# A change to a kernel

A Trainium2 kernel in raw Bass for eight cores. Each change is traced through the code before it is run; then its result is given, and at the end why.

## The inputs

From the reference program:

~~~python
kernel_name = 'mk_hybrid_d1_jaxref_1024_637ef4'
~~~

The reference program's inputs, by name, type and shape, before any split over the cores:

~~~text
L0_attn_a_x: float32 [4, 8192, 1024]
L0_attn_a_W_proj: float32 [4096, 1024]
L0_attn_a_A: float32 [1, 1, 1024]
L0_attn_a_Bp: float32 [1, 1024, 1]
L0_attn_a_D: float32 [1]
L0_attn_a_W_delta: float32 [1024, 1024]
L0_attn_a_b_delta: float32 [1024]
L0_attn_b_Wq: float32 [1024, 1024]
L0_attn_b_bq: float32 [1024]
L0_attn_b_Wk: float32 [1024, 1024]
L0_attn_b_bk: float32 [1024]
L0_attn_b_Wv: float32 [1024, 1024]
L0_attn_b_bv: float32 [1024]
L0_ffn_W: float32 [1024, 1024]
L0_ffn_b: float32 [1024]
L0_ffn_lora_down: float32 [4, 100]
L0_ffn_lora_up: float32 [50, 4]
L0_ffn_down_aux: float32 [100, 1024]
L0_ffn_up_aux: float32 [1024, 50]
~~~

## The kernel

This version passes the check below. Parts that the changes do not touch are left out, as marked.

~~~python
from contextlib import ExitStack
import numpy as np
import ml_dtypes
import concourse.bass as bass
import concourse.mybir as mybir
from concourse.bass_utils import run_bass_kernel_spmd
F32 = mybir.dt.float32
BF16 = mybir.dt.bfloat16
AX = mybir.AxisListType.X
AF = mybir.ActivationFunctionType
ALU = mybir.AluOpType
NT = 64
NQ = 32
KR = 4
NS = KR * NQ
LAST = (KR - 1) * NQ
EPS = 1e-5
ISQ = 1.0 / 32.0
NXN = 12
FOLD_AT = {2: 1, 3: 3, 4: 3, 5: 3, 6: 3, 7: 3}
def folds_before(g):
    return sum(n for k, n in FOLD_AT.items() if k < g)
CHUNK = (0, 2, 1, 3)
def chunk_piece(r, q):
    if r == 0:
        return q - 14 if 14 <= q < 30 else None
    a, b = q * 10 // 16, (q + 1) * 10 // 16
    return a if b > a and a < 16 else None
class Arena:
    def __init__(self, nc, at):
        self.nc, self.at = nc, at
    def new(self, name, shape, dt):
        size = int(np.prod(shape[1:])) * (2 if dt == BF16 else 4)
        t = self.nc.alloc_sbuf_tensor_at(name, shape, dt, offset=self.at)
        self.at += (size + 31) // 32 * 32
        return t
def landed(e, sems, i):
    n = len(sems)
    e.wait_ge(sems[i % n], 16 * (i // n + 1))
def out_rows(h):
    return np.concatenate([np.arange(128 * i + 64 * h, 128 * i + 64 * h + 64) for i in range(NT)])
def build():
    nc = bass.Bass("TRN2", target_bir_lowering=False)
    def dram_in(n, s, dt=F32):
        return nc.dram_tensor(n, s, dt, kind="ExternalInput").ap()
    def scratch(n, s, dt=F32):
        return nc.dram_tensor(n, s, dt, kind="Internal").ap()
# ... lines 48 to 54 left out
    rows_d = dram_in("rows", [5, 1024])
# ... lines 56 to 61 left out
    out_d = nc.dram_tensor("out", [4096, 1024], F32, kind="ExternalOutput").ap()
# ... lines 63 to 95 left out
    bf_bc = base.new("bf_bc", [128, 1024], F32)
# ... lines 97 to 100 left out
    A1_bc = z1.new("A1_bc", [128, 1024], F32)
    bd_bc = z1.new("bd_bc", [128, 1024], F32)
# ... lines 103 to 106 left out
    R2 = z2.new("R2", [128, 1024], F32)
    BC = z2.new("BC", [128, 1024], F32)
# ... lines 109 to 112 left out
    st = Arena(nc, stage_at)
    stg = [st.new(f"stg{p}", [128, 1024], F32) for p in range(3)]
    prod = nc.alloc_sbuf_tensor_at("prod", [128, 3712], F32, offset=stage_at)
    xn_at = p1.at
# ... lines 117 to 136 left out
    D_ = [p2.new(f"dl{p}", [128, 1024], F32) for p in range(2)]
    p2_at, p2.at = p2.at, xn_at
    s2 = Arena(nc, stage_at)
    E_ = [s2.new(f"ea{p}", [128, 1024], F32) for p in range(2)]
# ... lines 141 to 145 left out
    x2 = [p2.new(f"x2_{p}", [128, 1024], F32) for p in range(2)]
    xn3b = [p2.new(f"xn3b{p}", [128, 1024], BF16) for p in range(2)]
    assert p2.at <= wc_at, (p2.at, wc_at)
    p2b = Arena(nc, p2_at)
    xn2b = p2b.new("xn2b", [128, 1024], BF16)
    xn2T = [p2b.new(f"xn2T{p}", [128, 8, 128], BF16) for p in range(2)]
    sq3 = p2b.new("sq3", [128, 1024], BF16)
    Cs = p2b.new("Cs", [128, 1024], F32)
    assert p2b.at <= xn_at
    p2c = Arena(nc, wc_at)
    Wq = p2c.new("Wq", [128, 8, 1024], BF16)
    Wk = p2c.new("Wk", [128, 8, 1024], BF16)
    M = nc.alloc_sbuf_tensor_at("M", [128, 8, 1024], BF16, offset=zone1)
    qa = Arena(nc, zone1 + 16384)
    qo0 = qa.new("qo0", [128, 4, 8, 128], BF16)
    xqT = [qa.new(f"xqT{p}", [128, 8, 512], BF16) for p in range(2)]
    qo = [qo0, qa.new("qo1", [128, 4, 8, 128], BF16)]
    bkB = qa.new("bkB", [128, 8, 128], BF16)
    ch = [Arena(nc, zone2), Arena(nc, zone1)]
    KT = [ch[p].new(f"KT{p}", [128, 16, 8, 128], BF16) for p in range(2)]
    V = [ch[p].new(f"V{p}", [128, 16, 1024], BF16) for p in range(2)]
# ... lines 167 to 169 left out
    P = [at.new(f"P{p}", [128, 2048], BF16) for p in range(2)]
    PT = [at.new(f"PT{p}", [128, 16, 128], BF16) for p in range(2)]
    bv_bc = at.new("bv_bc", [128, 1024], F32)
    zs = [at.new(f"zs{p}", [128, 1024], F32) for p in range(2)]
    zl = [at.new(f"zl{p}", [128, 1024], F32) for p in range(2)]
    xo = [nc.alloc_sbuf_tensor_at(f"xo{p}", [128, 1024], BF16, offset=at.at - 8192 + p * 2048) for p in range(2)]
    c2b = nc.alloc_sbuf_tensor_at("c2b", [128, 1024], F32, offset=at.at - 4096)
    junk2 = at.new("junk2", [128, 1024], BF16)
    lr = Arena(nc, zone2)
    WvT = lr.new("WvT", [128, 8, 1024], BF16)
    x2l = [lr.new(f"x2l{p}", [128, 1024], F32) for p in range(2)]
    x3 = [lr.new(f"x3_{p}", [128, 1024], F32) for p in range(2)]
# ... lines 182 to 184 left out
    znT = [lr.new(f"znT{p}", [128, 8, 128], BF16) for p in range(2)]
# ... lines 186 to 188 left out
    END = max(at.at, over1, p2c.at)
    assert END <= 229368, (END, at.at, over1, p2c.at)
    def banks(*named):
        with ExitStack() as st:
            return [st.enter_context(nc.psum_tensor(n, [128, 512 * k], F32)) for n, k in named]
# ... lines 194 to 200 left out
    PS, PV, EP = banks(("PS", 4), ("PV", 2), ("EP", 2))
    S = nc.alloc_semaphore
    def ring(n, k):
        return [S(f"{n}{p}") for p in range(k)]
    cb_ld, cf_ld, row_ld, eps_v = S("cb_ld"), S("cf_ld"), S("row_ld"), S("eps_v")
    lora_ld = S("lora_ld")
    stg_ld = ring("stg_ld", 3)
    stg_p = S("stg_p")
# ... lines 209 to 211 left out
    bs1_v, mv1_v, r1_s, nm1_v, xn1_s = S("bs1_v"), S("mv1_v"), S("r1_s"), S("nm1_v"), S("xn1_s")
    g02_mm, g35_mm = S("g02_mm"), S("g35_mm")
    ra_mm, rb_mm, rc_mm, ra_v, rb_v, rc_v = (S(n) for n in ("ra_mm", "rb_mm", "rc_mm", "ra_v", "rb_v", "rc_v"))
    f_mm, f_cp, r1a_s = S("f_mm"), S("f_cp"), S("r1a_s")
# ... lines 216 to 221 left out
    y_mm, c_mm, cs_v, x1_v, x1b_p = S("y_mm"), S("c_mm"), S("cs_v"), S("x1_v"), S("x1b_p")
# ... lines 223 to 235 left out
    qT_ld = ring("qT_ld", 3)
    s_mm, mx_v, mm_v, nbk_v, nb_v, al_s, ex_s, l_v = (S(n) for n in (
        "s_mm", "mx_v", "mm_v", "nbk_v", "nb_v", "al_s", "ex_s", "l_v"))
    rl_v, alp_v = S("rl_v"), S("alp_v")
    PT_ld = ring("PT_ld", 2)
    pv_mm, z_v = S("pv_mm"), S("z_v")
    z_st, zl_ld = ring("z_st", 2), ring("zl_ld", 2)
    zp_p, znT_ld = S("zp_p"), ring("znT_ld", 2)
    wv_mm, x2l_ld, x2b_p, x3_v = S("wv_mm"), ring("x2l_ld", 2), S("x2b_p"), S("x3_v")
    bs4_v, mv4_v, r4a_s, r4b_s, nm4_v, xn4_s = (S(n) for n in ("bs4_v", "mv4_v", "r4a_s", "r4b_s", "nm4_v", "xn4_s"))
    xn4T_ld = ring("xn4T_ld", 2)
    x3f_p, f2_mm, ot_v = S("x3f_p"), S("f2_mm"), S("ot_v")
    o_st = ring("o_st", 2)
    def product(t, out, lhs, rhs, sem):
        for h in range(2):
            for k in range(8):
                ins = t.matmul(out[:, h * 512:(h + 1) * 512], lhs(k), rhs(k, h), start=(k == 0), stop=(k == 7))
        ins.then_inc(sem, 1)
    def halves(w):
        return lambda k, h: w[:, k, h * 512:(h + 1) * 512]
    def ffn_out(q):
        return EP[:, :] if q < NQ - 5 else PS[:, 0:1024]
    def tensor_lora_down(t):
        t.wait_ge(lora_ld, 64)
        for h in range(2):
            ins = t.matmul(LoA[0:4, h * 512:(h + 1) * 512], ldT[:, :], da_sb[:, h * 512:(h + 1) * 512],
                           start=True, stop=True)
        ins.then_inc(lora_mm, 1)
    def tensor_lora_up(t):
        t.wait_ge(lora_cp, 1)
        for h in range(2):
            ins = t.matmul(LoB[0:50, h * 512:(h + 1) * 512], luT[:, :], t1[:, h * 512:(h + 1) * 512],
                           start=True, stop=True)
        ins.then_inc(lora_mm, 1)
    def tensor_lora_block(t, m):
        lo_ps = (LoA, LoB)[m % 2]
        t.wait_ge(lora_cp, 2)
        if m >= 2 and m % 2 == 0:
            t.wait_ge(lora_cp, 2 + m // 2)
        if m >= 2 and m % 2 == 1:
            t.wait_ge(lora_v, m // 2)
        for h in range(2):
            ins = t.matmul(lo_ps[:, h * 512:(h + 1) * 512], t2[:, m * 128:(m + 1) * 128],
                           uaT[:, h * 512:(h + 1) * 512], start=True, stop=True)
        ins.then_inc(lora_mm, 1)
    def tensor_pass1(t):
        t.wait_ge(cb_ld, 16)
        fold = 0
        def block(ps, c0, n, i, row, col, first, last):
            xn = xn1[i % NXN]
            return t.matmul(ps[:, c0:c0 + n], xn[:, row * 128:(row + 1) * 128], xn[:, col * 128:col * 128 + n],
                            start=first, stop=last)
        def rows_0_1(i):
            t.wait_ge(xn1_s, i + 1)
            xn = xn1[i % NXN]
            block(G0, 0, 512, i, 0, 0, i == 0, i == NT - 1)
            block(G1, 0, 512, i, 0, 4, i == 0, i == NT - 1)
            block(G2, 0, 512, i, 1, 1, i == 0, i == NT - 1)
            t.matmul(Srow[0:2, :], half0, xn[:, 0:512], start=(i == 0), stop=False)
            return t.matmul(Srow[0:2, :], half1, xn[:, 512:1024], start=False, stop=(i == NT - 1))
        def rows_2_4(i):
            block(G3, 0, 512, i, 2, 2, i == 0, i == NT - 1)
            block(G4, 0, 512, i, 3, 3, i == 0, i == NT - 1)
            return block(G5, 0, 512, i, 4, 4, i == 0, i == NT - 1)
        def rotating(g, parts, sem):
            for row, col, c0, n in parts:
                for i in range(8 * g, 8 * g + 8):
                    ins = block(rot, c0, n, i, row, col, i == 8 * g, i == 8 * g + 7)
            ins.then_inc(sem, 1)
        def fold_half(u):
            m, h = u // 2, u % 2
            if u == 0:
                t.wait_ge(stg_p, 16)
            for k in range(8):
                ins = t.matmul(rot[:, :], Wp0[:, k, m * 128:(m + 1) * 128], WdT[:, k, h * 512:(h + 1) * 512],
                               start=(k == 0), stop=(k == 7))
            ins.then_inc(f_mm, 1)
        for g in range(8):
            nf = FOLD_AT.get(g, 0)
# ... lines 315 to 365 left out
    def column_sum(t):
        t.wait_ge(srow_cp, 1)
        t.wait_ge(cf_ld, 16)
        for j in range(4):
            ins = t.matmul(Srow[:, 2 * j:2 * j + 2], s_row[:, j * 128:(j + 1) * 128], sel2, start=True, stop=True)
        ins.then_inc(scol_mm, 1)
    def tensor_sums(t):
        t.wait_ge(shl_v, 2)
        t.wait_ge(row_v, 1)
        t.wait_ge(prod_v, 3)
        for h in range(2):
            for j, s_ in enumerate((s_hi, s_lo)):
                for k in range(8):
                    ins = t.matmul(PCs[:, h * 512:(h + 1) * 512], s_[:, k, :], WcT[:, k, h * 512:(h + 1) * 512],
                                   start=(j == 0 and k == 0), stop=(j == 1 and k == 7))
        ins.then_inc(cs_mm, 1)
    PRODS = []
# ... lines 383 to 403 left out
    def tensor_delta(t, i):
        landed(t, xnT_ld, i)
        if i == 0:
            t.wait_ge(prod_v, 5)
            t.wait_ge(row_v, 5)
            t.wait_ge(f_cp, 16)
        elif i == 1:
            t.wait_ge(zb_v, 1)
        else:
            t.wait_ge(cs_v, i - 1)
        product(t, PZ, lambda k: xnT[i % 5][:, k, :], halves(W_dd), z_mm)
    def tensor_total(t, i):
        t.wait_ge(g_v, i + 1)
        t.wait_ge(zb_v, min(i + 2, NT))
        for h in range(2):
            ins = t.matmul(PZ[:, h * 512:(h + 1) * 512], ones_b, g_[i % 2][:, h * 512:(h + 1) * 512],
                           start=True, stop=True)
        ins.then_inc(c_mm, 1)
    def tensor_y(t, i):
        if i == 0:
            t.wait_ge(stg_p, 48)
            t.wait_ge(rc_v, 8)
            t.wait_ge(prod_v, 6)
# ... lines 427 to 438 left out
    def tensor_ffn(t, i):
        landed(t, xn2T_ld, i)
        if i == 0:
            t.wait_ge(r2_v, 1)
        else:
            t.wait_ge(x2_v, i)
        product(t, PF, lambda k: xn2T[i % 2][:, k, :], halves(W_eff), ff_mm)
# ... lines 446 to 453 left out
        elif u in (10, 11):
# ... lines 455 to 499 left out
    def queries(t, v, ps):
        j, e = v // 8, v % 8
        if e == 0:
            t.wait_ge(xqT_ld[j % 2], 64 * (j // 2 + 1))
        for k in range(8):
            ins = t.matmul(ps, M[:, k, e * 128:(e + 1) * 128], xqT[j % 2][:, k, :], start=(k == 0), stop=(k == 7))
        ins.then_inc(q_mm, 1)
    def tensor_attention(t):
        def scores(m):
            r, q = m // NQ, m % NQ
            if m < 3:
                t.wait_ge(q_cp, 8)
                lhs = qo[0][:, m, :, :]
            else:
                landed(t, qT_ld, m - 3)
                lhs = qT[m % 3]
            if q == 0:
                t.wait_ge(KT_ld[r % 2], 256 * (r // 2 + 1))
            if m == 0:
                t.wait_ge(c2_v, 1)
                t.wait_ge(s0_v, 1)
                t.wait_ge(ccol_v, 2)
            else:
                t.wait_ge(ex_s, m)
            for b in range(4):
                for c in range(8):
                    ins = t.matmul(PS[:, b * 512:(b + 1) * 512], lhs[:, c, :],
                                   KT[r % 2][:, 4 * b:4 * b + 4, c, :], start=(c == 0), stop=(c == 7))
                ins.then_inc(s_mm, 1)
        def values(n):
            r, q = n // NQ, n % NQ
            landed(t, PT_ld, n)
            if q == 0:
                t.wait_ge(V_ld[r % 2], 256 * (r // 2 + 1))
            if n == 0:
                t.wait_ge(q_cp, 8)
            else:
                t.wait_ge(z_v, n)
            for j in range(16):
                for h in range(2):
                    ins = t.matmul(PV[:, h * 512:(h + 1) * 512], PT[n % 2][:, j, :],
                                   V[r % 2][:, j, h * 512:(h + 1) * 512], start=(j == 0), stop=(j == 15))
            ins.then_inc(pv_mm, 1)
        def project(q):
            landed(t, znT_ld, q)
            if q == 0:
                t.wait_ge(wv_ld, 128)
            if q >= 2:
                t.wait_ge(ot_v, min(q - 1, NQ - 5))
                t.wait_ge(x3_v, q)
            elif q == 1:
                t.wait_ge(x3_v, 1)
            product(t, EP, lambda k: znT[q % 2][:, k, :], halves(WvT), wv_mm)
        def ffn(q):
            landed(t, xn4T_ld, q)
            if q < NQ - 5:
                t.wait_ge(x3_v, q + 2)
            else:
                t.wait_ge(ex_s, NS)
            if q > 0:
                t.wait_ge(ot_v, q)
            product(t, ffn_out(q), lambda k: xn4T[q % 2][:, k, :], halves(W_eff), f2_mm)
        for n in range(-2, NS + 3):
            if n + 2 < NS:
                scores(n + 2)
            if n < 12:
                for v in range(16 + 4 * n, 20 + 4 * n):
                    if v < 10:
                        t.wait_ge(q_cp, 8)
                    else:
                        t.wait_ge(q_cp, v - 1)
                    queries(t, v, EP[:, (v % 2) * 512:(v % 2) * 512 + 512])
            if n - 3 >= LAST:
                ffn(n - 3 - LAST)
            if 0 <= n < NS:
                values(n)
            if LAST <= n - 1 < NS:
                project(n - 1 - LAST)
    def stats(v, src, st, bs_v, done, out, out_v):
        v.bn_stats(st[:, 0:6], src[:, 0:512]).then_inc(bs_v, 1)
        v.bn_stats(st[:, 6:12], src[:, 512:1024]).then_inc(bs_v, 1)
        v.wait_ge(bs_v, done)
        v.bn_aggr(out, st[:, :]).then_inc(out_v, 1)
    def vector_pass1(v):
        v.memset(s_eps[:, :], EPS).then_inc(eps_v, 1)
        v.memset(rp[:, :, :], 0.0).then_inc(eps_v, 1)
        def add_rot(g, j, mm, sem):
            v.wait_ge(mm, g + 1)
            if g == 0:
                v.tensor_copy(racc[:, j, :], rot[:, :]).then_inc(sem, 1)
            else:
                v.wait_ge(sem, g)
                v.tensor_add(racc[:, j, :], racc[:, j, :], rot[:, :]).then_inc(sem, 1)
        for b in range(NT // 2):
            for i in (2 * b, 2 * b + 1):
                landed(v, x_ld, i)
                stats(v, xr[i % 6], bst[i % 4], bs1_v, 2 * i + 2, mv1[:, i, :], mv1_v)
            if b >= 4 and b % 4 == 0:
                add_rot(b // 4 - 1, 0, ra_mm, ra_v)
            if b >= 5 and b % 4 == 1:
                add_rot(b // 4 - 1, 1, rb_mm, rb_v)
            if b >= 6 and b % 4 == 2:
                add_rot(b // 4 - 1, 2, rc_mm, rc_v)
            v.wait_ge(r1_s, 2 * b + 2)
            v.scalar_tensor_tensor(nm1[:, 2 * b:2 * b + 2], mv1[:, 2 * b:2 * b + 2, 0], -1.0, r1[:, 2 * b:2 * b + 2],
                                   ALU.mult, ALU.mult).then_inc(nm1_v, 2)
            if b == 3:
                for m in (1, 3, 5, 7):
                    v.wait_ge(lora_mm, 3 + m)
                    v.tensor_copy(W_eff[:, m, :], LoB[:, :]).then_inc(lora_v, 1)
        def row_part(j, src, a, b, n):
            v.wait_ge(row_v, j)
            v.scalar_tensor_tensor(junk1[:, 0:n], src, 1.0, WcN[:, a, b * 128:b * 128 + n], ALU.mult, ALU.mult,
                                   accum_out=rp[:, a, ROWS_OF[a]:ROWS_OF[a] + 1]).then_inc(row_v, 1)
            ROWS_OF[a] += 1
        def product_part(j, src, a):
            at_, first, n = PRODS[j]
            v.tensor_mul(prod[:, at_:at_ + n], src, WcT[:, a, first:first + n]).then_inc(prod_v, 1)
        ROWS_OF = [0] * 8
        v.wait_ge(stg_p, 48)
        v.wait_ge(g02_mm, 1)
        v.wait_ge(eps_v, 2)
        add_rot(7, 0, ra_mm, ra_v)
        product_part(0, G0[:, :], 0)
        product_part(1, G1[:, :], 0)
        product_part(2, G2[:, 128:512], 1)
        row_part(0, G2[:, :], 1, 1, 512)
        v.wait_ge(scol_mm, 1)
        v.tensor_copy(scol[:, 0:4], Srow[:, 0:8:2]).then_inc(scol_v, 1)
        v.tensor_copy(scol[:, 4:8], Srow[:, 1:8:2]).then_inc(scol_v, 1)
        v.wait_ge(scol_v, 2)
        v.tensor_copy(s_hi[:, :, :], scol[:, :].to_broadcast([128, 8, 128])).then_inc(shl_v, 1)
        v.wait_ge(shl_v, 1)
        v.tensor_sub(s_lo[:, :, :], scol[:, :].to_broadcast([128, 8, 128]), s_hi[:, :, :]).then_inc(shl_v, 1)
        add_rot(7, 1, rb_mm, rb_v)
        row_part(1, G0[:, 128:512], 0, 1, 384)
# ... lines 636 to 663 left out
    def vector_tables(v):
        v.wait_ge(row_ld, 80)
        v.wait_ge(cs_mm, 1)
        v.tensor_mul(BCp[:, :], BC[:, :], PCs[:, :]).then_inc(bc_v, 1)
        v.wait_ge(uc_mm, 1)
        v.tensor_mul(R2[:, :], R2[:, :], PU[:, :]).then_inc(r2_v, 1)
    def vector_pass2(v):
        def x2_add(i):
            v.wait_ge(ff_mm, i + 1)
            v.wait_ge(x1b_p, i + 1)
            if i >= 2:
                if i - 2 < NT:
                    landed(v, x2_st, i - 2)
                v.wait_ge(xn3_s, i - 1)
            m = mv3[i % 2]
            v.scalar_tensor_tensor(x2[i % 2][:, :], PF[:, :], 1.0, x1b[i % 2][:, :], ALU.mult, ALU.add,
                                   accum_out=m[:, 0:1]).then_inc(x2_v, 1)
        def mean3(i):
            m = mv3[i % 2]
            v.wait_ge(x2_v, i + 1)
            v.scalar_tensor_tensor(m[:, 4:5], m[:, 0:1], -1.0 / 1048576.0, m[:, 0:1], ALU.mult,
                                   ALU.mult).then_inc(m3_v, 1)
            v.wait_ge(m3_v, i + 1)
            v.tensor_scalar_add(m[:, 4:5], m[:, 4:5], EPS).then_inc(e3_v, 1)
        def scaled(i):
            v.wait_ge(dl_s, i + 1)
            if i == 0:
                v.wait_ge(bc_v, 1)
            if i >= 2:
                v.wait_ge(y_mm, i - 1)
                v.wait_ge(c_mm, i - 1)
            v.tensor_mul(g_[i % 2][:, :], D_[i % 2][:, :], BCp[:, :]).then_inc(g_v, 1)
        def x1_add(i):
            v.wait_ge(y_mm, i + 1)
            v.wait_ge(u_p, i + 1)
            if i >= 2:
                v.wait_ge(xn2_s, i - 1)
                v.wait_ge(x1b_p, i - 1)
            v.tensor_add(x1[i % 2][:, :], PY[:, :], E_[i % 2][:, :]).then_inc(x1_v, 1)
        def running(i):
            landed(v, x_ld, NT + i)
            if i == 0:
                v.tensor_copy(u1b[:, :], xr[(NT + i) % 6][:, :]).then_inc(u1_v, 1)
            else:
                v.wait_ge(cs_v, i)
                v.wait_ge(u_p, i)
                v.tensor_add(u1b[:, :], Cs[:, :], xr[(NT + i) % 6][:, :]).then_inc(u1_v, 1)
        def carry(i):
            v.wait_ge(c_mm, i + 1)
            if i == 0:
                v.tensor_copy(Cs[:, :], PZ[:, :]).then_inc(cs_v, 1)
            else:
                v.tensor_add(Cs[:, :], Cs[:, :], PZ[:, :]).then_inc(cs_v, 1)
        def stats2(i):
            v.wait_ge(x1_v, i + 1)
            stats(v, x1[i % 2], bst[2 + i % 2], bs2_v, 2 * i + 2, mv2[i % 2][:, 0:2], mv2_v)
        def delta_in(i):
            v.wait_ge(z_mm, i + 1)
            if i >= 2:
                v.wait_ge(da_p, i - 1)
            v.tensor_add(D_[i % 2][:, :], PZ[:, :], bd_bc[:, :]).then_inc(zb_v, 1)
        def prepare_qk():
            v.tensor_copy(bqh[:, :, 0], bqT).then_inc(bq_v, 1)
            v.wait_ge(bq_v, 1)
            v.tensor_sub(bqh[:, :, 1], bqT, bqh[:, :, 0]).then_inc(bq_v, 1)
            v.tensor_mul(dotb[:, 0:8], bqT, bkT).then_inc(dot_v, 1)
            v.wait_ge(dot_v, 1)
            v.reduce_sum(dotb[:, 8:9], dotb[:, 0:8], AX).then_inc(dot_v, 1)
# ... lines 732 to 752 left out
    def vector_queries(v):
        v.tensor_copy(bkB[:, :, :], bkT.to_broadcast([128, 8, 128])).then_inc(bk_v, 1)
        v.wait_ge(c_done, 1)
        v.tensor_copy(c_col[:, :], Pc[:, 0:16:2]).then_inc(ccol_v, 1)
        v.wait_ge(ccol_v, 1)
        v.tensor_add(c_col[:, :], c_col[:, :], Pc[:, 1:16:2]).then_inc(ccol_v, 1)
        v.wait_ge(c2_done, 1)
        v.tensor_copy(c2b[:, :], Pc2[:, :]).then_inc(c2_v, 1)
        v.wait_ge(s0_mm, 1)
        v.tensor_scalar_mul(dotb[:, 9:10], Ps0[:, 0:1], ISQ).then_inc(s0_v, 1)
        v.wait_ge(c2_v, 1)
        v.wait_ge(s0_v, 1)
    def vector_attention(v):
        def key_bias(q):
            landed(v, xo_ld, q)
            if q > 0:
                v.wait_ge(kq_v, q)
            v.scalar_tensor_tensor(junk2[:, :], xo[q % 2][:, :], ISQ, c2b[:, :], ALU.mult, ALU.mult,
                                   accum_out=kap[:, q:q + 1]).then_inc(kq_v, 1)
            v.wait_ge(kq_v, q + 1)
            v.tensor_scalar_add(kap[:, q:q + 1], kap[:, q:q + 1], dotb[:, 9:10]).then_inc(kap_v, 1)
        def queries_out(u):
            j, e = u // 8, u % 8
            v.wait_ge(q_mm, u + 1)
            if e == 0 and j >= 2:
                landed(v, q_st, j - 2)
            v.tensor_scalar_add(qo[j % 2][:, :, e, :], EP[:, (u % 2) * 512:(u % 2) * 512 + 512],
                                c_col[:, e:e + 1]).then_inc(q_cp, 1)
        def maxima(m, h):
            v.wait_ge(s_mm, 4 * m + 2 * h + 2)
            v.reduce_max(mxs[:, m % 4, h:h + 1], PS[:, h * 1024:(h + 1) * 1024], AX).then_inc(mx_v, 1)
        def bias(m):
            r, q, ms = m // NQ, m % NQ, mxs[:, m % 4, :]
# ... lines 786 to 798 left out
        def normalizer(m):
            r, q, c = m // NQ, m % NQ, m % 4
            if r == 0:
                return
            v.wait_ge(ex_s, m + 1)
            v.wait_ge(al_s, m - NQ + 1)
            if r > 1:
                v.wait_ge(l_v, m - 2 * NQ + 1)
            v.scalar_tensor_tensor(l_run[:, q:q + 1], l_run[:, q:q + 1], al[:, c:c + 1], ls[:, c:c + 1],
                                   ALU.mult, ALU.add).then_inc(l_v, 1)
            if r == KR - 1:
                v.wait_ge(l_v, m - NQ + 1)
                v.reciprocal(rl[:, c:c + 1], l_run[:, q:q + 1]).then_inc(rl_v, 1)
                v.wait_ge(rl_v, q + 1)
                v.tensor_mul(alp[:, c:c + 1], al[:, c:c + 1], rl[:, c:c + 1]).then_inc(alp_v, 1)
        def sums(n):
            r, p = n // NQ, n % 2
            v.wait_ge(pv_mm, n + 1)
            if r == KR - 1:
                q = n - LAST
                v.wait_ge(zp_p, q + 1)
                if q >= 2:
                    landed(v, znT_ld, q - 2)
                v.scalar_tensor_tensor(zn[p][:, :], PV[:, :], rl[:, n % 4:n % 4 + 1], zl[p][:, :], ALU.mult,
                                       ALU.add).then_inc(z_v, 1)
                return
            if n >= 2:
                landed(v, z_st, n - 2)
            if r == 0:
                v.tensor_copy(zs[p][:, :], PV[:, :]).then_inc(z_v, 1)
            else:
                landed(v, zl_ld, n - NQ)
                v.scalar_tensor_tensor(zs[p][:, :], zl[p][:, :], al[:, n % 4:n % 4 + 1], PV[:, :], ALU.mult,
                                       ALU.add).then_inc(z_v, 1)
        def x3_add(q):
            v.wait_ge(wv_mm, q + 1)
            v.wait_ge(x2b_p, q + 1)
            if q >= 2:
                v.wait_ge(xn4_s, q - 1)
                v.wait_ge(x3f_p, q - 1)
            v.tensor_add(x3[q % 2][:, :], EP[:, :], x2l[q % 2][:, :]).then_inc(x3_v, 1)
            v.wait_ge(x3_v, q + 1)
            stats(v, x3[q % 2], bst[q % 2], bs4_v, 2 * q + 2, mv4[q % 2][:, 0:2], mv4_v)
        def shift4(q):
            v.wait_ge(r4b_s, q + 1)
            m = mv4[q % 2]
            v.scalar_tensor_tensor(m[:, 3:4], m[:, 0:1], -1.0, m[:, 2:3], ALU.mult, ALU.mult).then_inc(nm4_v, 1)
        def out_add(q):
            v.wait_ge(f2_mm, q + 1)
            v.wait_ge(x3f_p, q + 1)
            if q >= 2:
                landed(v, o_st, q - 2)
            v.tensor_add(ot[q % 2][:, :], ffn_out(q), x3f[q % 2][:, :]).then_inc(ot_v, 1)
        key_bias(0)
        for n in range(-2, NS + 4):
            if 0 <= n - 1 < LAST:
                sums(n - 1)
            if LAST <= n - 2 < NS:
                x3_add(n - 2 - LAST)
            if n + 2 < NS:
                maxima(n + 2, 0)
            if LAST <= n - 2 < NS:
                shift4(n - 2 - LAST)
            if n + 2 < NS:
                maxima(n + 2, 1)
                bias(n + 2)
            if n < 12:
                for u in range(16 + 4 * n, 20 + 4 * n):
                    queries_out(u)
            if n + 3 < NQ:
                key_bias(n + 3)
            if LAST <= n - 3 < NS:
                out_add(n - 3 - LAST)
            if n + 2 < NS:
                normalizer(n + 2)
            if LAST <= n < NS:
                sums(n)
    def inv_std(s, src, out, sem_a, sem_b, count, inc):
        s.activation(out, src, AF.Ln, bias=s_eps[:, :]).then_inc(sem_a, inc)
        s.wait_ge(sem_a, count)
        s.activation(out, out, AF.Exp, scale=-0.5).then_inc(sem_b, inc)
    def scalar_pass1(s):
        s.preload_act_table_set("natural_log_exp_and_others")
        s.wait_ge(eps_v, 1)
        def fold_copy(u):
            m, h = u // 2, u % 2
            s.wait_ge(f_mm, u + 1)
            s.copy(W_dd[:, m, h * 512:(h + 1) * 512], rot[:, :]).then_inc(f_cp, 1)
        fold = 0
        for b in range(NT // 2 + 4):
            if b < NT // 2:
# ... lines 890 to 892 left out
                for i in (2 * b, 2 * b + 1):
                    if i >= NXN:
                        s.wait_ge(rc_mm, (i - NXN) // 8 + 1)
                    s.activation(xn1[i % NXN][:, :], xr[i % 6][:, :], AF.Identity, bias=nm1[:, i:i + 1],
                                 scale=r1[:, i:i + 1]).then_inc(xn1_s, 1)
            if b == 1:
                s.wait_ge(lora_mm, 1)
# ... lines 900 to 921 left out
        def normal1(i):
            landed(s, x_ld, NT + i)
            if i >= 1:
                landed(s, xnT_ld, i - 1)
            s.activation(xnb[:, :], xr[(NT + i) % 6][:, :], AF.Identity, bias=nm1[:, i:i + 1],
                         scale=r1[:, i:i + 1]).then_inc(xnb_s, 1)
        def softplus(i):
            s.wait_ge(zb_v, i + 1)
            s.activation(D_[i % 2][:, :], D_[i % 2][:, :], AF.Exp).then_inc(e_s, 1)
            s.wait_ge(e_s, i + 1)
            s.activation(D_[i % 2][:, :], D_[i % 2][:, :], AF.Ln, bias=1.0).then_inc(dl_s, 1)
        def decay(i):
            s.wait_ge(da_p, i + 1)
            s.activation(E_[i % 2][:, :], E_[i % 2][:, :], AF.Exp).then_inc(ea_s, 1)
        def normal2(i):
            s.wait_ge(mv2_v, i + 1)
            m = mv2[i % 2]
            s.activation(m[:, 3:4], m[:, 0:1], AF.Identity, scale=-1.0).then_inc(n2_s, 1)
            inv_std(s, m[:, 1:2], m[:, 2:3], r2a_s, r2b_s, i + 1, 1)
            s.wait_ge(r2b_s, i + 1)
            s.activation(m[:, 4:5], m[:, 3:4], AF.Identity, scale=m[:, 2:3]).then_inc(n2_s, 1)
            s.wait_ge(n2_s, 2 * i + 2)
            if i >= 1:
                landed(s, xn2T_ld, i - 1)
            s.activation(xn2b[:, :], x1[i % 2][:, :], AF.Identity, bias=m[:, 4:5],
                         scale=m[:, 2:3]).then_inc(xn2_s, 1)
        def square3(i):
            m = mv3[i % 2]
            s.wait_ge(x2_v, i + 1)
            if i >= 1:
                s.wait_ge(q3_s, i)
            s.activation(sq3[:, :], x2[i % 2][:, :], AF.Square, accum_out=m[:, 1:2]).then_inc(q3_s, 1)
            s.activation(m[:, 3:4], m[:, 0:1], AF.Identity, scale=-1.0 / 1024.0).then_inc(n3_s, 1)
        def rstd3(i):
            m = mv3[i % 2]
            s.wait_ge(q3_s, i + 1)
            s.wait_ge(e3_v, i + 1)
            s.activation(m[:, 2:3], m[:, 1:2], AF.Ln, bias=m[:, 4:5], scale=1.0 / 1024.0).then_inc(r3a_s, 1)
            s.wait_ge(r3a_s, i + 1)
            s.activation(m[:, 2:3], m[:, 2:3], AF.Exp, scale=-0.5).then_inc(r3b_s, 1)
            s.wait_ge(r3b_s, i + 1)
            s.activation(m[:, 5:6], m[:, 3:4], AF.Identity, scale=m[:, 2:3]).then_inc(n3_s, 1)
        def normal3(i):
            s.wait_ge(n3_s, 2 * i + 2)
            m = mv3[i % 2]
            if i >= 2:
                s.wait_ge(xn3_st[i % 2], 32 * (i // 2))
            s.activation(xn3b[i % 2][:, :], x2[i % 2][:, :], AF.Identity, bias=m[:, 5:6],
                         scale=m[:, 2:3]).then_inc(xn3_s, 1)
        def fold_qk_copy(u):
            m, h = u // 2, u % 2
            s.wait_ge(m_mm, u + 1)
            ps = Mq[u % 2] if u < 8 else Mq[u % 4]
            s.copy(M[:, m, h * 512:(h + 1) * 512], ps[:, :]).then_inc(m_cp, 1)
# ... lines 976 to 994 left out
    def scalar_queries(s):
        s.wait_ge(ccol_v, 2)
        for e in range(8):
            s.wait_ge(q_mm, e + 1)
            s.activation(qo[0][:, :, e, :], Mq[e % 4][:, :], AF.Identity, bias=c_col[:, e:e + 1],
                         scale=1.0).then_inc(q_cp, 1)
    def scalar_attention(s):
        def probs(m):
            r, q, c = m // NQ, m % NQ, m % 4
            s.wait_ge(nb_v, m + 1)
            if r > 0:
                s.activation(al[:, c:c + 1], nb[(r - 1) % 2][:, q:q + 1], AF.Exp, bias=nb[r % 2][:, q:q + 1],
                             scale=-1.0).then_inc(al_s, 1)
            if m >= 2:
                landed(s, PT_ld, m - 2)
            acc = l_run[:, q:q + 1] if r == 0 else ls[:, c:c + 1]
            s.activation(P[m % 2][:, :], PS[:, :], AF.Exp, bias=nb[r % 2][:, q:q + 1], scale=ISQ,
                         accum_out=acc).then_inc(ex_s, 1)
        def normal4(q):
            s.wait_ge(mv4_v, q + 1)
            m = mv4[q % 2]
            inv_std(s, m[:, 1:2], m[:, 2:3], r4a_s, r4b_s, q + 1, 1)
            s.wait_ge(nm4_v, q + 1)
            if q >= 2:
                landed(s, xn4T_ld, q - 2)
            s.activation(xn4[q % 2][:, :], x3[q % 2][:, :], AF.Identity, bias=m[:, 3:4],
                         scale=m[:, 2:3]).then_inc(xn4_s, 1)
        for n in range(-2, NS + 2):
            if LAST <= n - 2 < NS:
                normal4(n - 2 - LAST)
            if n + 2 < NS:
                probs(n + 2)
    def rows_of(w_d, k0, k1):
        return w_d[k0 * 128:k1 * 128, :].rearrange("(k p) c -> p k c", p=128)
    def gpsimd_pass1(g):
        for out, src in ((ldT, ldT_d), (da_sb, da_d), (luT, luT_d), (uaT, uaT_d)):
            g.dma_start(out=out[:, :], in_=src[:, :]).then_inc(lora_ld, 16)
        def ask(u):
            src = (wp0_d, wdT_d, wcT_d, wcN_d, wT_d, wrT_d)[u // 8]
            k = u % 8
            if u >= 3:
                g.wait_ge(stg_p, u - 2)
            g.dma_start(out=stg[u % 3][:, :], in_=src[k * 128:(k + 1) * 128, :]).then_inc(stg_ld[u % 3], 16)
        def take(u):
            k = u % 8
            if u == 16:
                g.wait_ge(lora_mm, 10)
            if u == 32:
                g.wait_ge(lora_cp, 6)
                g.wait_ge(lora_v, 4)
                g.wait_ge(cf_ld, 16)
            landed(g, stg_ld, u)
            st = stg[u % 3]
            if u < 32:
                g.tensor_copy((Wp0, WdT, WcT, WcN)[u // 8][:, k, :], st[:, :]).then_inc(stg_p, 1)
            elif u < 40:
                g.tensor_add(W_eff[:, k, :], W_eff[:, k, :], st[:, :]).then_inc(stg_p, 1)
            else:
                g.tensor_scalar_mul(WrT[:, k, :], st[:, :], Dcol).then_inc(stg_p, 1)
        g.wait_ge(xn1_s, 2)
        for u in range(48):
            ask(u)
            if u >= 2:
                take(u - 2)
        take(46)
        take(47)
    def gpsimd_pass2(g):
        def decay_in(i):
            g.wait_ge(dl_s, i + 1)
            if i >= 2:
                g.wait_ge(x1_v, i - 1)
            g.tensor_mul(E_[i % 2][:, :], D_[i % 2][:, :], A1_bc[:, :]).then_inc(da_p, 1)
        def x1_bias(i):
            g.wait_ge(x1_v, i + 1)
            if i >= 2:
                g.wait_ge(x2_v, i - 1)
            g.tensor_add(x1b[i % 2][:, :], x1[i % 2][:, :], bf_bc[:, :]).then_inc(x1b_p, 1)
        def decay_out(i):
            g.wait_ge(ea_s, i + 1)
            if i == 0:
                g.wait_ge(r2_v, 1)
            g.tensor_mul(E_[i % 2][:, :], E_[i % 2][:, :], R2[:, :]).then_inc(t_p, 1)
        def with_x(i):
            g.wait_ge(u1_v, i + 1)
            g.wait_ge(t_p, i + 1)
            g.tensor_add(E_[i % 2][:, :], E_[i % 2][:, :], u1b[:, :]).then_inc(u_p, 1)
        for n in range(-3, NT):
            if n + 3 < NT:
                if n == -3:
                    g.wait_ge(uc_mm, 1)
                    g.wait_ge(row_ld, 80)
                g.wait_ge(u1_v, n + 4)
                decay_in(n + 3)
            if 0 <= n + 1 < NT:
                x1_bias(n + 1)
            if n + 3 < NT:
                decay_out(n + 3)
                with_x(n + 3)
            if 4 <= n < 20:
                k = (n - 4) // 2
                w, w_d = ((Wq, wq_d), (Wk, wk_d))[n % 2]
                g.dma_start(out=w[:, k, :], in_=w_d[k * 128:(k + 1) * 128, :]).then_inc(wqk_ld, 16)
    def load_v(g, c, j):
        g.dma_start(out=V[c % 2][:, j, :], in_=sc_xn3[16 * CHUNK[c] + j, :, :]).then_inc(V_ld[c % 2], 16)
    def store_q(g, j):
        g.wait_ge(q_cp, 8 * (j + 1))
        g.dma_start(out=sc_qT[4 * j:4 * j + 4, :, :].rearrange("a p c -> p a c"),
                    in_=qo[j % 2][:, :, :, :]).then_inc(q_st[j % 2], 16)
    def load_xo(g, q):
        if q >= 2:
            g.wait_ge(kq_v, q - 1)
        g.dma_start(out=xo[q % 2][:, :], in_=sc_xn3[q, :, :]).then_inc(xo_ld[q % 2], 16)
    def load_qT(g, m):
        if m >= 6:
            g.wait_ge(s_mm, 4 * (m - 2))
        if m < NQ and (m == 3 or m % 4 == 0):
            landed(g, q_st, m // 4)
        g.dma_start(out=qT[m % 3][:, :, :], in_=sc_qT[m % NQ, :, :]).then_inc(qT_ld[m % 3], 16)
    def gpsimd_queries(g):
# ... lines 1114 to 1123 left out
        load_qT(g, 3)
        g.dma_start(out=bv_bc[:, :], in_=rows_d[4:5, :].to_broadcast([128, 1024])).then_inc(bv_ld, 16)
    def gpsimd_attention(g):
        def x2_load(q):
            if q >= 2:
                g.wait_ge(x3_v, q - 1)
            if q == 0:
                g.wait_ge(pv_mm, LAST)
                for p in range(2):
                    g.wait_ge(x2_st[p], 16 * NT // 2)
            g.dma_start(out=x2l[q % 2][:, :], in_=sc_x2[q, :, :]).then_inc(x2l_ld[q % 2], 16)
        for n in range(-2, NS + 4):
            r, q = n // NQ, n % NQ
# ... lines 1137 to 1143 left out
            if -1 <= n < 12 and n % 2 == 1:
                store_q(g, 2 + n // 2)
            if NQ <= n + 1 < NS:
                if n + 1 == NQ:
                    g.wait_ge(kq_v, NQ)
                g.wait_ge(z_v, n)
                landed(g, z_st, n + 1 - NQ)
                g.dma_start(out=zl[(n + 1) % 2][:, :], in_=sc_z[(n + 1) % NQ, :, :]).then_inc(zl_ld[(n + 1) % 2], 16)
            if 0 <= n < LAST and chunk_piece(r, q) is not None:
                if chunk_piece(r, q) == 0 and r == 0:
                    g.wait_ge(q_cp, 64)
                    for p in range(2):
                        g.wait_ge(q_st[p], 64)
                elif chunk_piece(r, q) == 0:
                    g.wait_ge(pv_mm, NQ * r)
                load_v(g, r + 1, chunk_piece(r, q))
            if n == LAST:
                g.wait_ge(pv_mm, LAST)
                for k in range(8):
                    g.dma_start(out=WvT[:, k, :], in_=wvT_d[k * 128:(k + 1) * 128, :]).then_inc(wv_ld, 16)
            if LAST <= n < NS:
                x2_load(n - LAST)
                g.wait_ge(alp_v, n - LAST + 1)
                landed(g, zl_ld, n - NQ)
                g.tensor_scalar_mul(zl[n % 2][:, :], zl[n % 2][:, :], alp[:, n % 4:n % 4 + 1]).then_inc(zp_p, 1)
                if n == LAST:
                    g.wait_ge(bv_ld, 16)
                landed(g, x2l_ld, n - LAST)
                g.tensor_add(x2l[n % 2][:, :], x2l[n % 2][:, :], bv_bc[:, :]).then_inc(x2b_p, 1)
            if LAST <= n - 3 < NS:
                k = n - 3 - LAST
                g.wait_ge(ot_v, k + 1)
                g.dma_start(out=out_d[k * 128:(k + 1) * 128, :], in_=ot[k % 2][:, :]).then_inc(o_st[k % 2], 16)
            if LAST <= n - 2 < NS:
                k = n - 2 - LAST
                g.wait_ge(x3_v, k + 1)
                if k >= 2:
                    g.wait_ge(ot_v, k - 1)
                g.tensor_add(x3f[k % 2][:, :], x3[k % 2][:, :], bf_bc[:, :]).then_inc(x3f_p, 1)
        for p in range(2):
            g.wait_ge(o_st[p], 16 * NQ // 2)
    def load_x(y, l):
        if 6 <= l < NT + 6:
            y.wait_ge(xn1_s, l - 5)
        elif l >= NT + 6:
            y.wait_ge(u1_v, l - NT - 5)
        i = l % NT
        y.dma_start(out=xr[l % 6][:, :], in_=x_d[i * 128:(i + 1) * 128, :]).then_inc(x_ld[l % 6], 16)
    def sync_pass1(y):
        load_x(y, 0)
        load_x(y, 1)
        y.dma_start(out=cb[:, :], in_=cb_d[:, :]).then_inc(cb_ld, 16)
        for l in range(2, 6):
            load_x(y, l)
        y.dma_start(out=cf[:, :], in_=cf_d[:, :]).then_inc(cf_ld, 16)
        for l in range(6, NT):
            load_x(y, l)
            if 20 <= l < 25:
                dst, r = ((A1_bc, 0), (R2, 1), (BC, 1), (bd_bc, 2), (bf_bc, 3))[l - 20]
                y.dma_start(out=dst[:, :], in_=rows_d[r:r + 1, :].to_broadcast([128, 1024])).then_inc(row_ld, 16)
    def sync_pass2(y):
        def flip1(i):
            y.wait_ge(xnb_s, i + 1)
            if i == 0:
                y.wait_ge(f_mm, 16)
            if i >= 5:
                y.wait_ge(y_mm, i - 4)
            y.dma_start_transpose(out=xnT[i % 5][:, :, :], in_=xnb[:, :]).then_inc(xnT_ld[0], 16)
        def flip2(i):
            y.wait_ge(xn2_s, i + 1)
            if i >= 2:
                y.wait_ge(ff_mm, i - 1)
            y.dma_start_transpose(out=xn2T[i % 2][:, :, :], in_=xn2b[:, :]).then_inc(xn2T_ld[0], 16)
        for l in range(NT, NT + 6):
            load_x(y, l)
        for n in range(-6, NT + 1):
            if n >= 1:
                i = n - 1
                y.wait_ge(x2_v, i + 1)
                y.dma_start(out=sc_x2[i // 2, 64 * (i % 2):64 * (i % 2) + 64, :],
                            in_=x2[i % 2][0:64, :]).then_inc(x2_st[i % 2], 16)
            if n + 6 < NT:
                flip1(n + 6)
            if 0 <= n + 3 and n + 9 < NT:
                load_x(y, NT + n + 9)
            if n >= 1:
                i = n - 1
                y.wait_ge(xn3_s, i + 1)
                for h in range(2):
                    y.dma_start(out=sc_xn3[32 * h + i // 2, 64 * (i % 2):64 * (i % 2) + 64, :],
                                in_=xn3b[i % 2][64 * h:64 * h + 64, :]).then_inc(xn3_st[i % 2], 16)
            if 0 <= n + 2 < NT:
                flip2(n + 2)
            if n in (NT - 7, NT - 5):
                j = (n - NT + 7) // 2
                y.wait_ge(u1_v, NT - 4 + 2 * j)
                for p in range(2):
                    y.wait_ge(xn3_st[p], 32 * 4 * (j + 1))
            if NT - 7 <= n < NT - 3:
                for i in range(2):
                    flip_query(y, (n - NT + 7) // 2, 2 * ((n - NT + 7) % 2) + i)
            if n == NT - 2:
                y.wait_ge(y_mm, NT)
                y.wait_ge(t_p, NT)
                for p in range(2):
                    y.wait_ge(xn3_st[p], 32 * 16)
            for j in {NT - 2: range(0, 5), NT - 1: range(5, 11), NT: range(11, 16)}.get(n, ()):
                flip_keys(y, 0, j)
    def flip_keys(y, c, j):
        y.dma_start_transpose(out=KT[c % 2][:, j, :, :],
                              in_=sc_xn3[16 * CHUNK[c] + j, :, :]).then_inc(KT_ld[c % 2], 16)
    def flip_query(y, j, i):
        y.dma_start_transpose(out=xqT[j % 2][:, :, i * 128:(i + 1) * 128],
                              in_=sc_xn3[4 * j + i, :, :]).then_inc(xqT_ld[j % 2], 16)
    def flip_queries(y, j):
        y.wait_ge(q_mm, 8 * (j - 1))
        for i in range(4):
            flip_query(y, j, i)
    def sync_queries(y):
        flip_queries(y, 2)
    def sync_attention(y):
        def flip_p(n):
            y.wait_ge(ex_s, n + 1)
            if n >= 2:
                y.wait_ge(pv_mm, n - 1)
            y.dma_start_transpose(out=PT[n % 2][:, :, :], in_=P[n % 2][:, :]).then_inc(PT_ld[n % 2], 16)
        def flip_xn4(q):
            y.wait_ge(xn4_s, q + 1)
            if q >= 2:
                y.wait_ge(f2_mm, q - 1)
            y.dma_start_transpose(out=xn4T[q % 2][:, :, :], in_=xn4[q % 2][:, :]).then_inc(xn4T_ld[q % 2], 16)
        def flip_z(q):
            y.wait_ge(z_v, LAST + q + 1)
            if q >= 2:
                y.wait_ge(wv_mm, q - 1)
            y.dma_start_transpose(out=znT[q % 2][:, :, :], in_=zn[q % 2][:, :]).then_inc(znT_ld[q % 2], 16)
        for n in range(-1, NS + 2):
            if n + 1 < NS:
                flip_p(n + 1)
            if n in (0, 2, 4, 6, 8):
                flip_queries(y, n // 2 + 3)
            r, q = n // NQ, n % NQ
            if 0 <= n < LAST and chunk_piece(r, q) is not None:
                if chunk_piece(r, q) == 0 and r == 0:
                    y.wait_ge(q_cp, 64)
                    for p in range(2):
                        y.wait_ge(q_st[p], 64)
                elif chunk_piece(r, q) == 0:
                    y.wait_ge(s_mm, 4 * NQ * r)
                flip_keys(y, r + 1, chunk_piece(r, q))
            if LAST <= n - 2 < NS:
                flip_xn4(n - 2 - LAST)
            if LAST <= n < NS:
                flip_z(n - LAST)
    with nc.Block() as blk:
        @blk.tensor
        def _(t):
            tensor_pass1(t)
            tensor_sums(t)
            tensor_pass2(t)
            tensor_queries(t)
            tensor_attention(t)
        @blk.vector
        def _(v):
            vector_pass1(v)
            vector_pass2(v)
            vector_queries(v)
            vector_attention(v)
        @blk.scalar
        def _(s):
            scalar_pass1(s)
            scalar_pass2(s)
            scalar_queries(s)
            scalar_attention(s)
        @blk.gpsimd
        def _(g):
            gpsimd_pass1(g)
            gpsimd_pass2(g)
            gpsimd_queries(g)
            gpsimd_attention(g)
        @blk.sync
        def _(y):
            sync_pass1(y)
            sync_pass2(y)
            sync_queries(y)
            sync_attention(y)
            for p in range(2):
                y.wait_ge(o_st[p], 16 * NQ // 2)
# ... lines 1332 to 1335 left out
    def arr(n):
        return np.asarray(inputs[n], f32)
# ... lines 1338 to 1371 left out
def kernel(**inputs):
    in_maps = make_inmaps(inputs)
    nc = build()
    res = run_bass_kernel_spmd(nc, in_maps, core_ids=list(range(8)))
    out = np.empty((4, 8192, 1024), np.float32)
    for c in range(8):
        out[c // 2, out_rows(c % 2)] = np.asarray(res.results[c]["out"], np.float32)
    return out
~~~

## The check

Each version is built for the chip and then run in the instruction-level simulator with its race detector on. The run must end, and the outputs must be finite and agree with the reference within bounds. A version can fail by a data race, a semaphore race, a deadlock, NaN or inf, wrong values, a read of memory that it has not written, or a refusal by the build. The simulator fills memory that was never written with NaN and refuses most reads of bytes that still belong to an earlier tile. The race detector takes semaphore waits and drains, with what follows from them, as order. Queue order serves between TensorE's matmuls and transposes, except in the row-tile case below; on another engine it does not order a compute instruction's write after an earlier compute instruction's read, whatever the distance. It also counts as data races, when nothing orders them, two engines on one PSUM bank and 32-partition quadrant, reads included; two matmuls from different row tiles of one tiling mode into one bank and quadrant; and two Pool instructions in which different Q7 cores both read or both write the same 16 partitions, the cores being counted from each operand's start partition. A wait on an engine's compute instruction covers its earlier compute instructions. Most reads of SBUF or PSUM bytes last written under another tensor's name are refused, padding included.

## Change 1, to the kernel above

~~~diff
--- before.py
+++ after.py
@@ -152,6 +152,8 @@
     sq3 = p2b.new("sq3", [128, 1024], BF16)
     Cs = p2b.new("Cs", [128, 1024], F32)
     assert p2b.at <= xn_at
+    stg_wr = [nc.alloc_sbuf_tensor_at(f"stg_wr{p}", [128, 1024], F32, offset=xn_at - 12288 + p * 4096)
+              for p in range(3)]
     p2c = Arena(nc, wc_at)
     Wq = p2c.new("Wq", [128, 8, 1024], BF16)
     Wk = p2c.new("Wk", [128, 8, 1024], BF16)
@@ -254,7 +256,9 @@
     def halves(w):
         return lambda k, h: w[:, k, h * 512:(h + 1) * 512]
     def ffn_out(q):
-        return EP[:, :] if q < NQ - 5 else PS[:, 0:1024]
+        return EP[:, :] if q < NQ - 5 or q == NQ - 2 else PS[:, 0:1024]
+    def wv_out(q):
+        return EP[:, :] if q < NQ - 1 else PS[:, 1024:2048]
     def tensor_lora_down(t):
         t.wait_ge(lora_ld, 64)
         for h in range(2):
@@ -544,22 +548,28 @@
             landed(t, znT_ld, q)
             if q == 0:
                 t.wait_ge(wv_ld, 128)
-            if q >= 2:
+            if q == NQ - 1:
+                t.wait_ge(ex_s, NS)
+            elif q >= 2:
                 t.wait_ge(ot_v, min(q - 1, NQ - 5))
                 t.wait_ge(x3_v, q)
             elif q == 1:
                 t.wait_ge(x3_v, 1)
-            product(t, EP, lambda k: znT[q % 2][:, k, :], halves(WvT), wv_mm)
+            product(t, wv_out(q), lambda k: znT[q % 2][:, k, :], halves(WvT), wv_mm)
         def ffn(q):
             landed(t, xn4T_ld, q)
             if q < NQ - 5:
                 t.wait_ge(x3_v, q + 2)
+            elif q == NQ - 2:
+                t.wait_ge(x3_v, NQ - 1)
             else:
                 t.wait_ge(ex_s, NS)
-            if q > 0:
+            if 0 < q < NQ - 2:
                 t.wait_ge(ot_v, q)
+            elif q == NQ - 1:
+                t.wait_ge(ot_v, q - 1)
             product(t, ffn_out(q), lambda k: xn4T[q % 2][:, k, :], halves(W_eff), f2_mm)
-        for n in range(-2, NS + 3):
+        for n in range(-2, NS - 1):
             if n + 2 < NS:
                 scores(n + 2)
             if n < 12:
@@ -569,12 +579,24 @@
                     else:
                         t.wait_ge(q_cp, v - 1)
                     queries(t, v, EP[:, (v % 2) * 512:(v % 2) * 512 + 512])
+            if n == NS - 2:
+                break
             if n - 3 >= LAST:
                 ffn(n - 3 - LAST)
             if 0 <= n < NS:
                 values(n)
             if LAST <= n - 1 < NS:
                 project(n - 1 - LAST)
+        values(NS - 2)
+        ffn(NQ - 5)
+        values(NS - 1)
+        project(NQ - 3)
+        ffn(NQ - 4)
+        project(NQ - 2)
+        project(NQ - 1)
+        ffn(NQ - 3)
+        ffn(NQ - 2)
+        ffn(NQ - 1)
     def stats(v, src, st, bs_v, done, out, out_v):
         v.bn_stats(st[:, 0:6], src[:, 0:512]).then_inc(bs_v, 1)
         v.bn_stats(st[:, 6:12], src[:, 512:1024]).then_inc(bs_v, 1)
@@ -616,7 +638,7 @@
             at_, first, n = PRODS[j]
             v.tensor_mul(prod[:, at_:at_ + n], src, WcT[:, a, first:first + n]).then_inc(prod_v, 1)
         ROWS_OF = [0] * 8
-        v.wait_ge(stg_p, 48)
+        v.wait_ge(stg_p, 40)
         v.wait_ge(g02_mm, 1)
         v.wait_ge(eps_v, 2)
         add_rot(7, 0, ra_mm, ra_v)
@@ -711,6 +733,7 @@
         def carry(i):
             v.wait_ge(c_mm, i + 1)
             if i == 0:
+                v.wait_ge(stg_p, 40)
                 v.tensor_copy(Cs[:, :], PZ[:, :]).then_inc(cs_v, 1)
             else:
                 v.tensor_add(Cs[:, :], Cs[:, :], PZ[:, :]).then_inc(cs_v, 1)
@@ -836,7 +859,7 @@
             if q >= 2:
                 v.wait_ge(xn4_s, q - 1)
                 v.wait_ge(x3f_p, q - 1)
-            v.tensor_add(x3[q % 2][:, :], EP[:, :], x2l[q % 2][:, :]).then_inc(x3_v, 1)
+            v.tensor_add(x3[q % 2][:, :], wv_out(q), x2l[q % 2][:, :]).then_inc(x3_v, 1)
             v.wait_ge(x3_v, q + 1)
             stats(v, x3[q % 2], bst[q % 2], bs4_v, 2 * q + 2, mv4[q % 2][:, 0:2], mv4_v)
         def shift4(q):
@@ -873,6 +896,19 @@
                 normalizer(n + 2)
             if LAST <= n < NS:
                 sums(n)
+            if n == NS - 2:
+                break
+        sums(NS - 1)
+        x3_add(NQ - 3)
+        shift4(NQ - 3)
+        out_add(NQ - 4)
+        x3_add(NQ - 2)
+        shift4(NQ - 2)
+        x3_add(NQ - 1)
+        shift4(NQ - 1)
+        out_add(NQ - 3)
+        out_add(NQ - 2)
+        out_add(NQ - 1)
     def inv_std(s, src, out, sem_a, sem_b, count, inc):
         s.activation(out, src, AF.Ln, bias=s_eps[:, :]).then_inc(sem_a, inc)
         s.wait_ge(sem_a, count)
@@ -1029,12 +1065,18 @@
     def gpsimd_pass1(g):
         for out, src in ((ldT, ldT_d), (da_sb, da_d), (luT, luT_d), (uaT, uaT_d)):
             g.dma_start(out=out[:, :], in_=src[:, :]).then_inc(lora_ld, 16)
+        def slot(u):
+            return (stg if u < 40 else stg_wr)[u % 3]
         def ask(u):
+            if u < 40:
+                g.wait_ge(xn1_s, u + 4 if u < 16 else 20 + (u - 16) * 3 // 2)
+            else:
+                g.wait_ge(f_mm, 16)
             src = (wp0_d, wdT_d, wcT_d, wcN_d, wT_d, wrT_d)[u // 8]
             k = u % 8
             if u >= 3:
                 g.wait_ge(stg_p, u - 2)
-            g.dma_start(out=stg[u % 3][:, :], in_=src[k * 128:(k + 1) * 128, :]).then_inc(stg_ld[u % 3], 16)
+            g.dma_start(out=slot(u)[:, :], in_=src[k * 128:(k + 1) * 128, :]).then_inc(stg_ld[u % 3], 16)
         def take(u):
             k = u % 8
             if u == 16:
@@ -1044,18 +1086,20 @@
                 g.wait_ge(lora_v, 4)
                 g.wait_ge(cf_ld, 16)
             landed(g, stg_ld, u)
-            st = stg[u % 3]
+            st = slot(u)
             if u < 32:
                 g.tensor_copy((Wp0, WdT, WcT, WcN)[u // 8][:, k, :], st[:, :]).then_inc(stg_p, 1)
             elif u < 40:
                 g.tensor_add(W_eff[:, k, :], W_eff[:, k, :], st[:, :]).then_inc(stg_p, 1)
             else:
                 g.tensor_scalar_mul(WrT[:, k, :], st[:, :], Dcol).then_inc(stg_p, 1)
-        g.wait_ge(xn1_s, 2)
         for u in range(48):
             ask(u)
-            if u >= 2:
+            if u >= 2 and u not in (40, 41):
                 take(u - 2)
+            if u == 39:
+                take(38)
+                take(39)
         take(46)
         take(47)
     def gpsimd_pass2(g):
@@ -1162,10 +1206,13 @@
                 for k in range(8):
                     g.dma_start(out=WvT[:, k, :], in_=wvT_d[k * 128:(k + 1) * 128, :]).then_inc(wv_ld, 16)
             if LAST <= n < NS:
-                x2_load(n - LAST)
+                if n < NS - 1:
+                    x2_load(n - LAST)
                 g.wait_ge(alp_v, n - LAST + 1)
                 landed(g, zl_ld, n - NQ)
                 g.tensor_scalar_mul(zl[n % 2][:, :], zl[n % 2][:, :], alp[:, n % 4:n % 4 + 1]).then_inc(zp_p, 1)
+                if n == NS - 1:
+                    x2_load(NQ - 1)
                 if n == LAST:
                     g.wait_ge(bv_ld, 16)
                 landed(g, x2l_ld, n - LAST)
@@ -1198,9 +1245,6 @@
         y.dma_start(out=cf[:, :], in_=cf_d[:, :]).then_inc(cf_ld, 16)
         for l in range(6, NT):
             load_x(y, l)
-            if 20 <= l < 25:
-                dst, r = ((A1_bc, 0), (R2, 1), (BC, 1), (bd_bc, 2), (bf_bc, 3))[l - 20]
-                y.dma_start(out=dst[:, :], in_=rows_d[r:r + 1, :].to_broadcast([128, 1024])).then_inc(row_ld, 16)
     def sync_pass2(y):
         def flip1(i):
             y.wait_ge(xnb_s, i + 1)
@@ -1216,6 +1260,9 @@
             y.dma_start_transpose(out=xn2T[i % 2][:, :, :], in_=xn2b[:, :]).then_inc(xn2T_ld[0], 16)
         for l in range(NT, NT + 6):
             load_x(y, l)
+            if l == NT + 1:
+                for dst, r in ((bd_bc, 2), (BC, 1), (A1_bc, 0), (R2, 1), (bf_bc, 3)):
+                    y.dma_start(out=dst[:, :], in_=rows_d[r:r + 1, :].to_broadcast([128, 1024])).then_inc(row_ld, 16)
         for n in range(-6, NT + 1):
             if n >= 1:
                 i = n - 1
@@ -1291,9 +1338,11 @@
                 elif chunk_piece(r, q) == 0:
                     y.wait_ge(s_mm, 4 * NQ * r)
                 flip_keys(y, r + 1, chunk_piece(r, q))
+            if n == NS - 1:
+                flip_z(NQ - 1)
             if LAST <= n - 2 < NS:
                 flip_xn4(n - 2 - LAST)
-            if LAST <= n < NS:
+            if LAST <= n < NS - 1:
                 flip_z(n - LAST)
     with nc.Block() as blk:
         @blk.tensor
~~~

### Trace

1. The hunks in order.
- `stg_wr`: three 4096-byte tensors at `xn_at - 12288 + p * 4096`.
- `ffn_out`: tile 30 goes back to EP; new `wv_out`: tile 31 goes to PS columns 1024:2048.
- `project` and `ffn`: waits for q = 29..31 altered, on `ex_s`, `x3_v`, `ot_v`.
- The tensor loop ends at n = 126 and a hand-ordered tail follows.
- `vector_pass1`: wait on `stg_p` lowered from 48 to 40.
- `carry(0)`: gains `v.wait_ge(stg_p, 40)`.
- `x3_add` reads `wv_out(q)`; the vector loop breaks after n = 126, with a tail.
- `gpsimd_pass1`: `slot(u)` picks stg for u < 40, `stg_wr` for 40..47; new pacing on `xn1_s` and `f_mm`; take order changed.
- `gpsimd_attention`: `x2_load(31)` moves behind the multiply that gives `zp_p` 32.
- Row loads move to `sync_pass2`, after l = 65.
- `flip_z(31)` moves ahead of `flip_xn4(29)`.

2. Where does `stg_wr` lie? The p2b arena holds xn2b (2048), two xn2T (2048 each), sq3 (2048) and Cs (4096), which is 12288 bytes from `p2_at`, and `assert p2b.at <= xn_at` holds. With equality, Cs is exactly `stg_wr[2]`; with slack of up to 4 KiB, Cs still overlaps slots 1 and 2. The allocation of p1 and of part of p2 is left out, so the slack and the earlier tenants are not printed. D_ ends by `p2_at`, hence below the new buffers. The first use waits `f_mm` 16, as `flip1` does.

3. Run the new take order. At u = 39: ask 39, take 37, then 38 and 39. At u = 40 and 41 there are asks only. u = 42: ask waits `stg_p` 40, take 40. u = 47: take 45, then 46 and 47. Each index is taken once. Slots: 40→1, 41→2, 42→0, 43→1, 44→2, 45→0, 46→1, 47→2. Ask 44 waits `stg_p` 42, so take 41 has finished with slot 2. The `stg_ld` counts stay u // 3 + 1. This closes.

4. Can the pacing hang? Ask 17 waits `xn1_s` 21; ask 39 waits 20 + 34 = 54, both below 64. `fold_half(0)` waits `stg_p` 16, and take 15 follows ask 17. Tile 20 needs `rc_mm` 2, groups 0 and 1, before the folds in group 2. Ask 40 needs `f_mm` 16, which rests, among others, on takes before 40, all of them ahead of it, and on scalar copies. No cycle shows; the left-out part of `tensor_pass1` is not guessed at.

5. Is prod safe with `stg_p` at 40? prod lies at `stage_at`, over stg. Now stg is last read by take 39, increment 40. `v.wait_ge(stg_p, 40)` closes that use.

6. Which later writers cover `stg_wr`? xn2b is written by `normal2(0)` after `x1_v`, after `y_mm` 1, after the tensor wait `t.wait_ge(stg_p, 48)` in `tensor_y(0)`. xn2T and sq3 come later still. These close. Cs is different: its first writer is `carry(0)`, with `c_mm` 1 and `stg_p` 40.

7. Does anything lift `carry(0)` above take 47? `stg_p` 40 says that takes 0..39 are done; it says nothing of 41, 44 or 47, which use slot 2. It is also already implied by the same engine's earlier wait. Follow `c_mm` 1 back: `tensor_total(0)` waits `g_v` 1 and `zb_v` 2. `scaled(0)` waits `dl_s` 1 and `bc_v` 1; `dl_s` 1 comes from `zb_v` 1; `delta` 0 and 1 wait on `xnT_ld`, `prod_v` 5, `row_v` 5, `f_cp` 16 and `zb_v` 1. `bc_v` waits `row_ld` 80 and `cs_mm`. None needs a take past 39. The first Pool signal after the takes, `da_p` 1, is needed only by `delta_in(2)`, whose matmul waits `cs_v` 1, given by `carry(0)` itself.

8. Could tensor program order place `tensor_y(0)` before `tensor_total(0)`, carrying `stg_p` 48 into `c_mm` 1? The loop of `tensor_pass2` is left out. Printed consumers run totals ahead of y: the Pool step n waits `u1_v` n+4, hence `carry(n+2)`, while it handles `x1_bias(n+1)`. At n = -1 it needs `carry(1)` beside `x1_bias(0)`. That points to totals being issued ahead, though y(0) itself is not located. `tensor_uc` is left out too. On the printed waits, the write of Cs is unordered with the DMA into slot 2 and with the Pool read of it.

9. Row loads: all five still give `row_ld` 80, and `load_x` for l = 64, 65 waits `xn1_s` 59, 60, so no cycle arises. `vector_tables` and the Pool wait 80. Whether an earlier wait protects bd_bc in `delta_in(0)` depends on left-out order.

10. Tensor tail: the loop's last full trip, n = 125, gives ffn 26, values 125, project 28. Then values 126, ffn 27, values 127, project 29, ffn 28, project 30, 31, ffn 29, 30, 31: each once. Project 31 writes PS banks 2 and 3 after `ex_s` 128. ffn 30 writes EP after `x3_v` 31, so `x3_add(30)` has read it. ffn 31 writes PS banks 0 and 1 after `ot_v` 30, so `out_add(29)` has read them. The Trainium skill's PSUM page requires order by bank and quadrant; these waits give it.

11. Tail progress: `sums(127)` needs `zp_p` 32, now given before `x2_load(31)` waits `x3_v` 30. `out_add(28)` allows Pool store 28, then `x3f(29)` gives `x3f_p` 30 for `x3_add(31)`. `out_add(29)` allows store 29 and `x3f(30)` for `out_add(30)`; store 30 then allows `x3f(31)`. `flip_z(31)` needs `wv_mm` 30, project 29, which precedes it; `flip_xn4(29)` needs `f2_mm` 28. No cycle.

12. The tail and the pacing close. The weak place is `carry(0)`: its count stops eight takes before the last reader of bytes that Cs overlays. A data race on Cs against `stg_wr` is expected, with only the unseen tensor order able to hide it.

Verdict before the run: it fails with a data race (chance of passing: 17 in 100).

### Result

The version failed with a data race.

~~~text
RaceCondition: Single-core race (core 0)
WRITE(Cs_145) without proper synchronization with prior op WRITE(stg_wr2_148) that updates stg_ld2 to 256, but this WRITE only waited on stg_ld2 >= 208. The prior op is SDMA packets on SWDGE queue 0 (qPoolDynamic) engines 0,1,2,3,4,5,6,7,8,9,10,11,12,13,14,15 (#51 on engine 0).
Prior Instruction I-24972 :  PL DMACopy out=[dt.float32@stg_wr2_148_set:[[1024, 128], [1, 1024]]] in=[dt.float32@wrT_set+917504:[[1024, 128], [1, 1024]]] queue=qPoolDynamic mode=Copy oob_is_err=True cce_op=AluOpType.bypass single_packet=False ant_dge_precooked=False  update:S[stg_ld2]+=16
Current Instruction I-16557 : DVE TensorCopy out=[dt.float32@Cs_145_set:[[1024, 128], [1, 1024]]] in=[dt.float32@PZ_set:[[1024, 128], [1, 1024]]]  update:S[cs_v]++1
Prior Instruction Traceback:
  File
~~~

## Why change 1 failed

Another version passed the same check. Against the failing version:

~~~diff
--- before.py
+++ after.py
@@ -733,7 +733,7 @@
         def carry(i):
             v.wait_ge(c_mm, i + 1)
             if i == 0:
-                v.wait_ge(stg_p, 40)
+                v.wait_ge(stg_p, 48)
                 v.tensor_copy(Cs[:, :], PZ[:, :]).then_inc(cs_v, 1)
             else:
                 v.tensor_add(Cs[:, :], Cs[:, :], PZ[:, :]).then_inc(cs_v, 1)
~~~

`Cs` and `stg_wr2` overlap: the message reports a write of `Cs` against a write of `stg_wr2`, and `stg_wr` is placed at `xn_at - 12288 + p * 4096`, where the p2b arena ends with `Cs`.

`carry(0)` is the first writer of `Cs`. Its only wait on the staging work is `v.wait_ge(stg_p, 40)`, which covers takes 0 to 39. Slot 2 is then loaded for u = 41, 44 and 47.

The message recounts this. Slot 2 serves u = 2, 5, ..., 47, sixteen loads, so `stg_ld2` ends at 16 × 16 = 256. Take 38 waits 16 × 13 = 208, the most that the vector engine inherits. The load named, `wrT` from element 917504 = 7 × 128 × 1024, is u = 47.

The repair's `v.wait_ge(stg_p, 48)` covers take 47. By then the Pool engine has waited `stg_ld2` 256 and read the slot, and takes 41 and 44 are covered too. This orders the accesses, so it is a cure.

The rule is from the message, the check as described above and the Trainium skill: engines are unsynchronized, and only semaphore waits and drains, with what follows from them, order a DMA before a vector write. A chip could corrupt `Cs` if the load came late, or `WrT` if the Pool read of it came late; not run. The passing kernel above had no `stg_wr`: every load used `stg`.

The trace in hindsight. Step 7 decided it: `stg_p` 40 "says nothing of 41, 44 or 47, which use slot 2", and the message's 208 against 256 is that gap.

Two statements, in steps 1 and 7, are false, and neither touches the cause. Step 1 says that waits for q = 29..31 are altered, but those of q = 29 are as before: `project` changes only for q = 31 and `ffn` only for q = 30 and 31. Step 7 says that `da_p` 1 is needed only by `delta_in(2)`, but the scalar engine's `decay(0)` waits for it too. `decay(0)` follows `dl_s` 1 and feeds `decay_out(0)` on Pool, so it orders nothing before `c_mm` 1, and the conclusion of step 7 holds.

Steps 2 and 8 rested on left-out lines. Step 2 left the slack open; the result settles that `Cs` and `stg_wr2` overlap. Step 8 left open whether y(0), with its `t.wait_ge(stg_p, 48)`, is issued ahead of `tensor_total(0)`; the result settles that nothing carried take 47's completion into `carry(0)`.

Step 4's unseen `tensor_pass1` waits and step 9's `bd_bc` doubt are settled by the passing version, which differs only in the one wait. That version also has the tail of steps 10 and 11 unchanged.

To carry over. When a change moves the last DMA loads into buffers laid over a later tensor, compare the first overwriter's wait count with the last take of those buffers, not with the last take of the old ones.
